# A change to a kernel

A Trainium2 kernel in raw Bass. Each change is traced through the code before it is run; then its result is given, and at the end why.

## The inputs

From the reference program:

~~~python
kernel_name = 'mk_conv_preact_d2_conv_nhwc1024_r4_ba72b6'
~~~

The reference program's inputs, by name, type and shape:

~~~text
x: float32 [8, 16, 16, 256]
L0_conv_w_qkv0: float32 [256, 768]
L0_conv_w_out0: float32 [256, 256]
L0_conv_w_qkv1: float32 [256, 768]
L0_conv_w_out1: float32 [256, 256]
L1_conv_Wq: float32 [256, 256]
L1_conv_bq: float32 [256]
L1_conv_Wk: float32 [256, 256]
L1_conv_bk: float32 [256]
L1_conv_Wv: float32 [256, 256]
L1_conv_bv: float32 [256]
L1_conv_Wo: float32 [256, 256]
L1_conv_bo: float32 [256]
L1_conv_sigma: float32 [1]
~~~

## The kernel

This version passes the check below. Parts that the changes do not touch are left out, as marked.

~~~python
import concourse.bass as bass
from concourse import mybir
from contextlib import ExitStack
FP32 = mybir.dt.float32
FP32R = mybir.dt.float32r
INT32 = mybir.dt.int32
ALU = mybir.AluOpType
ACT = mybir.ActivationFunctionType
AX = mybir.AxisListType
BATCHES, SIDE, DIM = 8, 16, 256
TOKENS = SIDE * SIDE
P = 128
TT = TOKENS // P
CC = DIM // P
# ... lines 15 to 35 left out
def build(nc, x, w_qkv0, w_out0, w_qkv1, w_out1, wq, bq, wk, bk, wv, bv, wo, bo, sigma, out):
    with ExitStack() as ctx:
        def sb(name, shape, dt=FP32):
            return ctx.enter_context(nc.sbuf_tensor(name, shape, dt))
        def sem(name):
            return ctx.enter_context(nc.semaphore(name))
# ... lines 42 to 92 left out
        rstd, nbias = [t[:, 0, :] for t in coef], [t[:, 1, :] for t in coef]
        xn = [sb(f"xn{k}", [P, CC, TOKENS]) for k in range(2)]
# ... lines 95 to 128 left out
        bank = [ctx.enter_context(nc.psum_tensor(f"bank{i}", [P, 512], FP32)) for i in range(8)]
# ... lines 130 to 134 left out
        late_s_bank, late_at_bank, late_pv_bank = [bank[0], bank[2]], bank[0], bank[5]
        last_s_bank, last_at_bank, last_pv_bank = [bank[3], bank[4]], [bank[2], bank[6]], [bank[7], bank[3]]
        o_last = o_even[:, :, :, :].rearrange("p h m a -> p (h m a)").rearrange("p (c n) -> p c n", c=CC)
        t_last, vp_last, at_last, y_last, x1b_last = x_in, x_res, q[:, 0, :, :], q[:, 1, :, :], k_v[:, 0, 0, :, :]
        attn_last, exp_col_last, log_col_last = wl1[:, 0, :, :], wl1[:, 1, :, :], wl1[:, 2, :, :]
        exp_row_last, log_row_last = wl1[:, 3, :, 0:P], wl1[:, 3, :, P:2 * P]
        t_late, vp_late, at_late = [wqkv_in[:, i // CC, i % CC, 0:2 * DIM].rearrange("p (c n) -> p c n", c=CC) for i in range(3)]
        proj_bank, q_bank = [bank[0], bank[2], bank[4], bank[5]], [bank[7], bank[0]]
        norm_bank = [bank[1], bank[6]]
        first_bank = [bank[0], bank[3]]
        fold_bank, values_fold_bank, first_q_bank = bank[7], bank[1], bank[7]
        xt_first = attn
        vp_banks, at_bank, pv_bank = [bank[6], bank[7]], bank[7], bank[1]
        x_loaded, x_half_loaded, stored = sem("x_loaded"), sem("x_half_loaded"), sem("stored")
        w_loaded = [sem(f"w_loaded{i}") for i in range(2)]
        qk_loaded, first_half_ready = sem("qk_loaded"), sem("first_half_ready")
        wout_loaded, l1_loaded, bias_loaded = sem("wout_loaded"), sem("l1_loaded"), sem("bias_loaded")
        iota_done, const_step, consts_ready = sem("iota_done"), sem("const_step"), sem("consts_ready")
        blank_ready = sem("blank_ready")
        head_ready = sem("head_ready")
        w_hi_done, w_split = sem("w_hi_done"), sem("w_split")
        fold_ready, fold_hi_done, fold_split = sem("fold_ready"), sem("fold_hi_done"), sem("fold_split")
        wot_ready, wot_done, bias_step = sem("wot_ready"), sem("wot_done"), sem("bias_step")
        r_split = sem("r_split")
        xt_ready = [sem(f"xt_ready{k}") for k in range(2)]
        norm_step = [sem(f"norm_step{k}") for k in range(2)]
        mv_cleared = sem("mv_cleared")
        var_ready = [sem(f"var_ready{k}") for k in range(2)]
# ... lines 163 to 168 stand in the diff
        kv_proj, kv_taken = sem("kv_proj"), sem("kv_taken")
        v_cleared, v_placed = sem("v_cleared"), [sem(f"v_placed{axis}") for axis in range(2)]
        q_proj, q_taken = sem("q_proj"), sem("q_taken")
        pe_waited = sem("pe_waited")
        kv_ready, o_ready = sem("kv_ready"), sem("o_ready")
        kv_masked, kv_masked_act = sem("kv_masked"), sem("kv_masked_act")
        o_even_done, o_done, ot_ready = sem("o_even_done"), sem("o_done"), sem("ot_ready")
        o_hi_done, o_lo_done = sem("o_hi_done"), sem("o_lo_done")
        y_ready, x1_ready, x1b_ready = sem("y_ready"), sem("x1_ready"), sem("x1b_ready")
        t_ready, t_hi_done, t_lo_done = sem("t_ready"), sem("t_hi_done"), sem("t_lo_done")
        row_done = sem("row_done")
        vp_ready, vp_hi_done, vp_lo_done = sem("vp_ready"), sem("vp_hi_done"), sem("vp_lo_done")
        s_ready, logits_done, max_ready = sem("s_ready"), sem("logits_done"), sem("max_ready")
        exp_done, sums_inverted = sem("exp_done"), sem("sums_inverted")
        soft_step, attn_ready = sem("soft_step"), sem("attn_ready")
        at_ready, at_hi_done, at_lo_done = sem("at_ready"), sem("at_hi_done"), sem("at_lo_done")
        pv_ready, out_ready = sem("pv_ready"), sem("out_ready")
        last_o_taken = sem("last_o_taken")
        late_t_taken, late_v_taken, late_at_taken = sem("late_t_taken"), sem("late_v_taken"), sem("late_at_taken")
        late_max, late_exp, late_inverse, half_stored = sem("late_max"), sem("late_exp"), sem("late_inverse"), sem("half_stored")
        x1_half, last_norm, last_hi, last_split = sem("x1_half"), sem("last_norm"), sem("last_hi"), sem("last_split")
        last_t_ready, last_t_taken, last_v_taken = sem("last_t_ready"), sem("last_t_taken"), sem("last_v_taken")
        last_logits, last_max, last_exp, last_inverse = sem("last_logits"), sem("last_max"), sem("last_exp"), sem("last_inverse")
        last_scaled, last_weights_ready = sem("last_scaled"), sem("last_weights_ready")
        last_at_ready, last_at_taken, last_pv_ready, last_y_ready = (sem("last_at_ready"), sem("last_at_taken"),
                                                                     sem("last_pv_ready"), sem("last_y_ready"))
        x_dram = x.rearrange("b h w d -> b (h w) d")
        out_dram = out.rearrange("b h w d -> b (h w) d")
# ... lines 197 to 257 left out
        def _(pool):
# ... lines 259 to 261 left out
            def turn(b):
# ... lines 263 to 265 left out
                for c in range(CC):
                    pool.tensor_tensor(xt_lo[:, c, :].rearrange("p (w h) -> p w h", w=SIDE), by_axis(xn[0][:, c, :], 0),
# ... lines 268 to 285 left out
            def add_bias(b):
                pool.wait_ge(x1_ready, b + 1)
                pool.wait_ge(out_ready, b)
                for t in range(TT):
                    last = pool.tensor_tensor(x1b[:, t, :], x1[:, t, :], bias_out[:, :], ALU.add)
# ... lines 291 to 299 left out
            def weights(b):
                pool.wait_ge(sums_inverted, b + 1)
                pool.tensor_tensor(attn[:, :, :], exp_col[:, :, :], inv_sum[:, 1, :].unsqueeze(2).broadcast_to([P, TT, TOKENS]), ALU.mult)
                pool.tensor_tensor(row_weights[:, :, :], exp_row[:, :, :], inv_sum[:, 0, :].unsqueeze(2).broadcast_to([P, TT, P]),
                                   ALU.mult).then_inc(soft_step, 1)
                pool.wait_ge(soft_step, b + 1)
                for t in range(TT):
                    own = attn[:, t, t * P:(t + 1) * P]
                    last = pool.tensor_tensor(own, row_weights[:, t, :], own, ALU.add)
# ... lines 309 to 315 left out
            add_bias(0)
            with pool.Fori(1, LAST - 1) as b:
                batch(b, True)
            batch(LAST - 1, False)
            pool.wait_ge(x1_ready, BATCHES)
            for t in range(TT):
                last = pool.tensor_tensor(x1b_last[:, t, :], x1[:, t, :], bias_out[:, :], ALU.add)
            last.then_inc(x1b_ready, 1)
            inverse_root(1, LAST)
            for t in range(TT):
                pool.wait_ge(late_inverse, t + 1)
                pool.tensor_tensor(attn[:, t, :], exp_col[:, t, :], inv_sum[:, 1, t:t + 1].broadcast_to([P, TOKENS]), ALU.mult)
                pool.tensor_tensor(row_weights[:, t, :], exp_row[:, t, :], inv_sum[:, 0, t:t + 1].broadcast_to([P, P]), ALU.mult
                                   ).then_inc(soft_step, 1)
                pool.wait_ge(soft_step, LAST + t)
                own = attn[:, t, t * P:(t + 1) * P]
                last = pool.tensor_tensor(own, row_weights[:, t, :], own, ALU.add)
            last.then_inc(attn_ready, 1)
        @block.scalar
        def _(act):
            act.dma_start(x_in[:, 1, :], x_dram[0, P:TOKENS, :]).then_inc(x_half_loaded, 16)
            act.dma_start(wl1[:, 1, :, :], wk.rearrange("(c p) n -> p c n", p=P)).then_inc(qk_loaded, 16)
            for axis, w in ((1, w_qkv1), (0, w_qkv0)):
                act.dma_start(wqkv_in[:, axis, 1, :], w[P:DIM, :]).then_inc(w_loaded[axis], 16)
            act.dma_start(wl1[:, 2, :, :], wv.rearrange("(c p) n -> p c n", p=P)).then_inc(l1_loaded, 16)
            act.dma_start(wout_in[:, 1, :, :], w_out1.rearrange("(c p) n -> p c n", p=P)).then_inc(wout_loaded, 16)
            def normalise(k, b):
                act.wait_ge(coef_ready[k], b + 1)
# ... lines 344 to 350 stand in the diff
            def take_kv(b, i):
                axis, t = tile_of(i)
                src = proj_bank[i]
                act.wait_ge(kv_proj, TILES * b + i + 1)
                act.activation(k_v[:, axis, t, :, :].rearrange("p i d -> p (i d)"), src[:, :], ACT.Copy).then_inc(kv_taken, 1)
            def place_rest(b):
                act.wait_ge(kv_taken, TILES * (b + 1))
                for s in range(BY_SYNC, SEQS):
                    tokens = slice(s * SIDE, (s + 1) * SIDE)
                    act.dma_start(v_wide[tokens, 0, :, s % NEAR, :], k_v[tokens, 0, :, 1, :]).then_inc(v_placed[0], 16)
            def take_q(b, i, scale=1.0, bank=None):
                act.wait_ge(q_proj, 2 * b + i + 1)
                act.activation(q[:, 1 - i, :, :].rearrange("p c n -> p (c n)"), (bank or q_bank[i])[:, :], ACT.Copy, scale=scale).then_inc(q_taken, 1)
            def mask_kv(b, axis):
                act.wait_ge(kv_ready, 2 * b + 2 - axis)
                for head in range(FOUR // HEAD):
                    own = slice(head % 2 * HEAD, (head % 2 + 1) * HEAD)
                    last = act.activation(kv[axis][:, 1, :, :, :, head // 2, own].rearrange("p t c s e -> p (t c s) e"),
                                          kv_bank[1][:, :].rearrange("p (a e) -> p a e", e=PAIR)[:, :, own], ACT.Copy,
                                          scale=head_scale[:, head:head + 1])
                last.then_inc(kv_masked_act, 1)
            def take_even(b, axis):
                act.wait_ge(o_ready, 2 * b + 2 - axis)
                for r in range(HALVES):
                    src = qkv_bank[r][:, :].rearrange("p (m s a) -> p m s a", m=TT * CC, s=2)
                    act.activation(o_even[:, r, :, :], src[:, :, 0, :], ACT.Copy, scale=parity[:, 0:1]).then_inc(o_even_done, 1)
            def split_o(b, axis, banks=ot_bank):
                act.wait_ge(ot_ready, 2 * b + 2 - axis)
                for c in range(CC):
                    last = act.activation(by_axis(o_hi[:, axis, c, :], axis),
                                          banks[1 - axis][:, c * TOKENS:(c + 1) * TOKENS].rearrange("p (s i) -> p s i", s=SIDE), ACT.Copy)
                last.then_inc(o_hi_done, 1)
# ... lines 383 to 391 left out
            def high_t(b):
                act.wait_ge(t_ready, b + 1)
                for c in range(CC):
                    last = act.activation(t_hi[:, c, :], t_bank[:, c * TOKENS:(c + 1) * TOKENS], ACT.Identity, bias=c1[:, c:c + 1])
                last.then_inc(t_hi_done, 1)
            def high_values(b, t):
                act.wait_ge(vp_ready, TT * b + t + 1)
                act.activation(vp_hi[:, t, :], vp_banks[t][:, 0:DIM], ACT.Copy).then_inc(vp_hi_done, 1)
            def attention(b):
                take_even(b, 1)
                high_t(b - 1)
                high_values(b - 1, 0)
                mask_kv(b, 0)
                high_values(b - 1, 1)
                take_even(b, 0)
                split_o(b, 1)
                take_kv(b + 1, 0)
                take_kv(b + 1, 1)
                split_o(b, 0)
                exponentials(b - 1, 0)
                exponentials(b - 1, 1)
                take_q(b + 1, 0)
            def project(b, far):
                if far:
                    normalise(0, b + 2)
                take_kv(b + 1, 2)
                take_kv(b + 1, 3)
                split_attn(b - 1)
                if not far:
                    place_rest(b + 1)
                take_q(b + 1, 1)
                normalise(1, b)
                mask_kv(b + 1, 1)
            def high_q(axis):
                act.wait_ge(w_loaded[axis], 32)
                act.activation(wqkv_hi[:, axis, :, 0:DIM], wqkv_in[:, axis, :, 0:DIM], ACT.Copy, scale=DIM ** -0.5)
            def high_kv(axis):
                act.activation(wqkv_hi[:, axis, :, DIM:3 * DIM], wqkv_in[:, axis, :, DIM:3 * DIM], ACT.Copy).then_inc(w_hi_done, 1)
            act.wait_ge(const_step, 1)
            act.activation(head_f[:, :], head_i[:, :], ACT.Copy).then_inc(head_ready, 1)
            def normalise_first():
                act.wait_ge(coef_ready[0], 1)
                act.activation(xn[0][:, 0, :], first_bank[0][:, 0:TOKENS], ACT.Identity,
                               bias=nbias[0][:, 0:1], scale=rstd[0][:, 0:1]).then_inc(xn_ready[0], 1)
            def place_first():
                act.wait_ge(v_cleared, 2)
                act.wait_ge(kv_taken, TT)
                for s in range(NEAR):
                    tokens = slice(s * SIDE, (s + 1) * SIDE)
                    act.dma_start(v_wide[tokens, 1, :, s % NEAR, :], k_v[tokens, 1, :, 1, :]).then_inc(v_placed[1], 16)
            def high_out():
                act.wait_ge(wout_loaded, 32)
                act.activation(wout_hi[:, :, :, :].rearrange("p a c n -> p (a c n)"),
                               wout_in[:, :, :, :].rearrange("p a c n -> p (a c n)"), ACT.Copy).then_inc(w_hi_done, 1)
            def high_fold(dst, step, src=y_bank):
                act.wait_ge(fold_ready, step)
                act.activation(dst[:, :, 0:DIM], src[:, :].rearrange("p (c n) -> p c n", c=CC), ACT.Copy).then_inc(fold_hi_done, 1)
            normalise_first()
            high_q(1)
            high_kv(1)
            high_q(0)
            high_kv(0)
            take_kv(0, 0)
            take_kv(0, 1)
            high_fold(g_hi, 1)
            place_first()
            take_kv(0, 2)
            take_kv(0, 3)
            act.wait_ge(kv_taken, TILES)
            for s in range(SEQS - FEW, SEQS):
                tokens = slice(s * SIDE, (s + 1) * SIDE)
                act.dma_start(v_wide[tokens, 0, :, s % NEAR, :], k_v[tokens, 0, :, 1, :]).then_inc(v_placed[0], 16)
            act.wait_ge(consts_ready, 2)
            take_q(0, 0, DIM ** -0.5, first_q_bank)
            mask_kv(0, 1)
            take_q(0, 1, DIM ** -0.5, first_q_bank)
            high_out()
            take_even(0, 1)
            mask_kv(0, 0)
            normalise(0, 1)
            take_even(0, 0)
            split_o(0, 1)
            take_kv(1, 0)
            take_q(1, 0)
            take_kv(1, 1)
            split_o(0, 0)
            take_kv(1, 2)
            normalise(0, 2)
            take_kv(1, 3)
            high_fold(wvo_hi, 3, values_fold_bank)
            mask_kv(1, 1)
            take_q(1, 1)
            normalise(1, 0)
            with act.Fori(1, LAST - 1) as b:
                attention(b)
                project(b, True)
            attention(LAST - 1)
            project(LAST - 1, False)
            take_even(LAST, 1)
            mask_kv(LAST, 0)
            split_o(LAST, 1, [bank[0], None])
            act.wait_ge(t_ready, LAST)
            for c in range(CC):
                last = act.activation(t_late[:, c, :], t_bank[:, c * TOKENS:(c + 1) * TOKENS], ACT.Identity, bias=c1[:, c:c + 1])
            last.then_inc(late_t_taken, 1)
            take_even(LAST, 0)
            act.wait_ge(ot_ready, 2 * BATCHES)
            act.activation(by_axis(o_last[:, 0, :], 0), bank[3][:, 0:TOKENS].rearrange("p (s i) -> p s i", s=SIDE), ACT.Copy
                           ).then_inc(last_o_taken, 1)
            for t in range(TT):
                act.wait_ge(vp_ready, TT * (LAST - 1) + t + 1)
                act.activation(vp_late[:, t, :], vp_banks[t][:, 0:DIM], ACT.Copy).then_inc(late_v_taken, 1)
            act.wait_ge(coef_ready[1], BATCHES)
            act.wait_ge(s_ready, TT * LAST)
            act.activation(xn[1][:, 0, :], last_x_bank[0][:, 0:TOKENS], ACT.Identity, bias=nbias[1][:, 0:1], scale=rstd[1][:, 0:1]
                           ).then_inc(last_norm, 1)
            act.wait_ge(last_norm, 1)
            act.activation(xn_hi[1][:, 0, :], xn[1][:, 0, :], ACT.Copy).then_inc(last_hi, 1)
            def late_exponentials(t):
                act.wait_ge(late_max, t + 1)
                act.activation(exp_row[:, t, :], log_row[:, t, :], ACT.Exp, bias=neg_max[:, 0, t:t + 1], accum_out=exp_sum[:, 0, t:t + 1])
                act.activation(exp_col[:, t, :], log_col[:, t, :], ACT.Exp, bias=neg_max[:, 1, t:t + 1], accum_out=exp_sum[:, 1, t:t + 1]
                               ).then_inc(late_exp, 1)
            def take_last_values(t):
# ... lines 516 to 540 left out
        def _(dve):
# ... lines 542 to 560 left out
            def statistics(k, b, banks=None):
                banks = banks or [norm_bank[k]] * CC
                dve.wait_ge(xt_ready[k], b + 1)
                for c in range(CC):
                    last = dve.bn_stats(moments[k][:, c, :], banks[c][:, c * TOKENS:(c + 1) * TOKENS])
                last.then_inc(norm_step[k], 1)
                dve.wait_ge(norm_step[k], STEPS * b + 1)
                dve.memset(gate[:, :], 0.0)
                for c in range(CC):
                    last = dve.bn_aggr(mv[k][:, :, c], moments[k][:, c, :])
                last.then_inc(norm_step[k], 1)
            def group_variance(k, b):
                dve.wait_ge(norm_step[k], STEPS * b + 2)
                dve.transpose(turned_mv[k][:, 0:2, :], mv[k][:, :, :]).then_inc(norm_step[k], 1)
                dve.wait_ge(norm_step[k], STEPS * b + 3)
                dve.tensor_reduce(group_sum[k][:, :], turned_mv[k][:, 0, :].rearrange("p (g i) -> p g i", g=GROUPS), AX.X, ALU.add
                                  ).then_inc(norm_step[k], 1)
                dve.wait_ge(norm_step[k], STEPS * b + 4)
                dve.scalar_tensor_tensor(off_mean[k][:, :].rearrange("p (g i) -> p g i", g=GROUPS),
                                         group_sum[k][:, :].unsqueeze(2).broadcast_to([P, GROUPS, GROUP]), 1.0 / GROUP,
                                         turned_mv[k][:, 0, :].rearrange("p (g i) -> p g i", g=GROUPS), ALU.mult, ALU.subtract
                                         ).then_inc(norm_step[k], 1)
                dve.wait_ge(norm_step[k], STEPS * b + 5)
                dve.tensor_tensor(turned_mv[k][:, 2, :], off_mean[k][:, :], off_mean[k][:, :], ALU.mult).then_inc(norm_step[k], 1)
                dve.wait_ge(norm_step[k], STEPS * b + 6)
                dve.tensor_reduce(square_sum[k][:, :], turned_mv[k][:, 1:3, :].rearrange("p s (g i) -> p g s i", g=GROUPS), AX.XY, ALU.add
                                  ).then_inc(norm_step[k], 1)
                dve.wait_ge(norm_step[k], STEPS * b + 7)
                dve.tensor_scalar(var_eps[k][:, :], square_sum[k][:, :], 1.0 / GROUP, EPS, ALU.mult, ALU.add).then_inc(var_ready[k], 1)
            def coefficients(k, b):
                dve.wait_ge(rstd_ready[k], b + 1)
                dve.scalar_tensor_tensor(rstd_nbias[k][:, 1, :], group_sum[k][:, :], -1.0 / GROUP, rstd_nbias[k][:, 0, :], ALU.mult, ALU.mult
                                         ).then_inc(norm_step[k], 1)
# ... lines 594 to 601 stand in the diff
            def mask_kv(b, axis):
                dve.wait_ge(kv_ready, 2 * b + 2 - axis)
                for pair in range(2):
                    last = dve.tensor_tensor(kv[axis][:, 0, :, :, :, pair, :].rearrange("p t c s e -> p (t c s) e"),
                                             kv_bank[0][:, :].rearrange("p (a e) -> p a e", e=PAIR),
                                             block_mask[:, pair * PAIR:(pair + 1) * PAIR].unsqueeze(1).broadcast_to([P, TT * CC * NEAR, PAIR]),
                                             ALU.mult)
                last.then_inc(kv_masked, 1)
            def take_odd(b, axis):
                for r in range(HALVES):
                    dve.wait_ge(o_even_done, 4 * b + 2 * (1 - axis) + r + 1)
                    src = qkv_bank[r][:, :].rearrange("p (m s a) -> p m s a", m=TT * CC, s=2)
                    last = dve.scalar_tensor_tensor(
                        o_tok[:, axis, :, :].rearrange("p t (c h a) -> p (t c) h a", c=CC, h=HALVES)[:, :, r, :],
                        src[:, :, 1, :], parity[:, 1:2], o_even[:, r, :, :], ALU.mult, ALU.add)
                last.then_inc(o_done, 1)
            def split_o(b, axis, banks=ot_bank):
                dve.wait_ge(o_hi_done, 2 * b + 2 - axis)
                for c in range(CC):
                    last = dve.tensor_tensor(by_axis(o_lo[:, axis, c, :], axis),
                                             banks[1 - axis][:, c * TOKENS:(c + 1) * TOKENS].rearrange("p (s i) -> p s i", s=SIDE),
                                             by_axis(o_hi[:, axis, c, :].bitcast(FP32), axis), ALU.subtract)
                last.then_inc(o_lo_done, 1)
            def logits(b, t, s_bank):
                dve.wait_ge(row_done, TT * (b + 1))
                dve.wait_ge(s_ready, TT * (b + 1))
                dve.scalar_tensor_tensor(log_row[:, t, :], s_bank[:, t * TOKENS + t * P:t * TOKENS + (t + 1) * P],
                                         row_term[:, t:t + 1], row_mask[:, :], ALU.add, ALU.add)
                dve.scalar_tensor_tensor(log_col[:, t, :], s_bank[:, t * TOKENS:(t + 1) * TOKENS],
                                         row_term[:, t:t + 1], col_mask[:, t, :], ALU.add, ALU.add).then_inc(logits_done, 1)
# ... lines 632 to 639 left out
            def final_sum(b, src=pv_bank):
# ... lines 641 to 643 left out
                dve.tensor_tensor(y_out[:, :, :].rearrange("p t d -> p (t d)"), src[:, :],
                                  x1b[:, :, :].rearrange("p t d -> p (t d)"), ALU.add).then_inc(out_ready, 1)
# ... lines 646 to 648 left out
            def low_t(b):
                dve.wait_ge(t_hi_done, b + 1)
                for c in range(CC):
                    last = dve.scalar_tensor_tensor(t_lo[:, c, :], t_bank[:, c * TOKENS:(c + 1) * TOKENS], c1[:, c:c + 1],
                                                    t_hi[:, c, :].bitcast(FP32), ALU.add, ALU.subtract)
                last.then_inc(t_lo_done, 1)
            def low_values(b, t):
                dve.wait_ge(vp_hi_done, TT * b + t + 1)
                dve.tensor_scalar(row_term[:, t:t + 1], vp_banks[t][:, DIM:DIM + 1], s0[:, :], None, ALU.add).then_inc(row_done, 1)
                dve.tensor_tensor(vp_lo[:, t, :], vp_banks[t][:, 0:DIM], vp_hi[:, t, :].bitcast(FP32), ALU.subtract
                                  ).then_inc(vp_lo_done, 1)
            def attention(b, far):
                take_odd(b, 1)
                low_t(b - 1)
                low_values(b - 1, 0)
                mask_kv(b, 0)
                low_values(b - 1, 1)
                logits(b - 1, 0, y_bank)
                logits(b - 1, 1, y_bank)
                take_odd(b, 0)
                split_o(b, 1)
                maxima(b - 1)
                if far:
                    statistics(0, b + 2)
                split_o(b, 0)
                if far:
                    group_variance(0, b + 2)
            def add_residual(b):
                dve.wait_ge(y_ready, b + 1)
                dve.wait_ge(res_loaded, 16 * (b + 1))
                dve.wait_ge(x1b_ready, b)
                dve.tensor_tensor(x1[:, :, :].rearrange("p t d -> p (t d)"), y_bank[:, :],
                                  x_res[:, :, :].rearrange("p t d -> p (t d)"), ALU.add).then_inc(x1_ready, 1)
            def project(b, far):
                invert_sums(b - 1)
                add_residual(b)
                if far:
                    coefficients(0, b + 2)
                statistics(1, b)
# ... lines 688 to 693 stand in the diff
                if far:
                    dve.wait_ge(q_proj, 2 * (b + 1) + 1)
                    split_xn(0, b + 2)
            def low_qkv(axis):
                dve.wait_ge(w_hi_done, 2 - axis)
                dve.scalar_tensor_tensor(wqkv_lo[:, axis, :, 0:DIM], wqkv_in[:, axis, :, 0:DIM], DIM ** -0.5,
                                         wqkv_hi[:, axis, :, 0:DIM].bitcast(FP32), ALU.mult, ALU.subtract)
                dve.tensor_tensor(wqkv_lo[:, axis, :, DIM:3 * DIM], wqkv_in[:, axis, :, DIM:3 * DIM],
                                  wqkv_hi[:, axis, :, DIM:3 * DIM].bitcast(FP32), ALU.subtract).then_inc(w_split, 1)
            def low_out():
                dve.wait_ge(w_hi_done, 3)
                dve.tensor_tensor(wout_lo[:, :, :, :].rearrange("p a c n -> p (a c n)"), wout_in[:, :, :, :].rearrange("p a c n -> p (a c n)"),
                                  wout_hi[:, :, :, :].rearrange("p a c n -> p (a c n)").bitcast(FP32), ALU.subtract).then_inc(w_split, 1)
            def low_fold(lo, hi, step, src=y_bank):
                dve.wait_ge(fold_hi_done, step)
                dve.tensor_tensor(lo[:, :, 0:DIM], src[:, :].rearrange("p (c n) -> p c n", c=CC),
                                  hi[:, :, 0:DIM].bitcast(FP32), ALU.subtract).then_inc(fold_split, 1)
            def take_wo():
                dve.wait_ge(wot_ready, 1)
                dve.tensor_copy(wo_t[:, :, :].rearrange("p c n -> p (c n)"), y_bank[:, :]).then_inc(wot_done, 1)
            def take_columns():
                dve.wait_ge(fold_ready, 2)
                const(dve.tensor_copy(r_col[:, :], fold_bank[:, DIM:DIM + CC]))
                dve.tensor_copy(c1[:, :], fold_bank[:, DIM + CC:DIM + 2 * CC]).then_inc(bias_step, 1)
                dve.tensor_copy(s0[:, :], fold_bank[:, DIM + 2 * CC:DIM + 2 * CC + 1]).then_inc(bias_step, 1)
                dve.tensor_tensor(bias_out[:, :], fold_bank[:, 0:DIM], bo_row[:, :], ALU.add).then_inc(bias_step, 1)
            def low_values_weights():
                dve.tensor_copy(wvo_hi[:, :, DIM:WIDE], r_col[:, :].unsqueeze(2).broadcast_to([P, CC, WIDE - DIM])).then_inc(r_split, 1)
# ... lines 722 to 725 left out
            def make_mask(i):
# ... lines 727 to 729 left out
                dve.tensor_tensor(dist, dist, dist, ALU.mult)
                const(dve.tensor_scalar(outside, ji[:, across, 0:width], same, -FAR, ALU.not_equal, ALU.mult))
                const(dve.scalar_tensor_tensor(mask, dist, neg_gw[:, :], outside, ALU.mult, ALU.add))
# ... lines 733 to 740 left out
            dve.tensor_scalar(parity[:, 0:1], parity[:, 1:2], -1.0, 1.0, ALU.mult, ALU.add).then_inc(consts_ready, 1)
            coefficients(0, 0)
            dve.wait_ge(coef_ready[0], 1)
            dve.tensor_scalar(xn[0][:, 1, :], first_bank[1][:, TOKENS:2 * TOKENS], rstd[0][:, 1:2], nbias[0][:, 1:2],
                              ALU.mult, ALU.add).then_inc(first_half_ready, 1)
            dve.wait_ge(first_half_ready, 1)
            dve.wait_ge(xn_ready[0], 1)
            for c in (1, 0):
                last = dve.tensor_copy(xt_first[:, c, :].rearrange("p (w h) -> p w h", w=SIDE), by_axis(xn[0][:, c, :], 0))
            last.then_inc(turned, 1)
            low_qkv(1)
            low_qkv(0)
            low_fold(g_lo, g_hi, 1)
            dve.wait_ge(bias_loaded, 5 * 16)
            dve.memset(scratch[:, 0, 0:P], 1.0).then_inc(bias_step, 1)
            dve.wait_ge(bias_step, 1)
            for c in range(CC):
                dve.tensor_scalar(bq_rep[:, c, :], scratch[:, 0, 0:P], bias_in[:, 0, c:c + 1], None, ALU.mult)
                last = dve.tensor_scalar(bv2_rep[:, c, :], scratch[:, 0, 0:P], bias_in[:, 2, c:c + 1], 2.0, ALU.mult, ALU.mult)
            last.then_inc(bias_step, 1)
            dve.wait_ge(bias_step, 2)
            const(dve.tensor_tensor(neg_gw[:, :], sig[:, :], sig[:, :], ALU.mult))
            const(dve.tensor_scalar(neg_gw[:, :], neg_gw[:, :], -2.0, None, ALU.mult))
            dve.reciprocal(neg_gw[:, :], neg_gw[:, :])
            for t in range(TT):
                last = dve.tensor_scalar(hcol[:, t:t + 1], pi[:, 1:2], float(t * SIDE // TT), None, ALU.add)
            const(last)
            masks = [(row_mask[:, :], P, 2, pi[:, 2:3], 1, pi[:, 1:2])]
            masks += [(col_mask[:, t, :], TOKENS, 1, hcol[:, t:t + 1], 2, pi[:, 2:3]) for t in range(TT)]
            make_mask(0)
            take_wo()
            make_mask(1)
            mask_kv(0, 1)
            statistics(0, 1)
            group_variance(0, 1)
            take_odd(0, 1)
            mask_kv(0, 0)
            coefficients(0, 1)
            split_xn(0, 1)
            take_odd(0, 0)
# ... lines 781 to 789 stand in the diff
            split_xn(0, 2)
            statistics(1, 0)
# ... lines 792 to 797 stand in the diff
            with dve.Fori(1, LAST - 1) as b:
                attention(b, True)
                project(b, True)
            attention(LAST - 1, False)
            project(LAST - 1, False)
            take_odd(LAST, 1)
            mask_kv(LAST, 0)
            split_o(LAST, 1, [bank[0], None])
            take_odd(LAST, 0)
            dve.wait_ge(ot_ready, 2 * BATCHES)
            dve.tensor_copy(by_axis(o_last[:, 1, :], 0), bank[4][:, TOKENS:2 * TOKENS].rearrange("p (s i) -> p s i", s=SIDE)
                            ).then_inc(last_o_taken, 1)
            def late_row_term(t):
                dve.wait_ge(late_v_taken, t + 1)
                dve.tensor_scalar(row_term[:, t:t + 1], vp_banks[t][:, DIM:DIM + 1], s0[:, :], None, ALU.add).then_inc(row_done, 1)
            def late_logits(t):
                dve.wait_ge(row_done, TT * (LAST - 1) + t + 1)
                dve.wait_ge(s_ready, TT * (LAST - 1) + t + 1)
                s_part = late_s_bank[t][:, t * TOKENS:(t + 1) * TOKENS]
                dve.scalar_tensor_tensor(log_row[:, t, :], s_part[:, t * P:(t + 1) * P], row_term[:, t:t + 1], row_mask[:, :], ALU.add, ALU.add)
                dve.scalar_tensor_tensor(log_col[:, t, :], s_part, row_term[:, t:t + 1], col_mask[:, t, :], ALU.add, ALU.add
                                         ).then_inc(logits_done, 1)
            def late_maxima(t):
                dve.wait_ge(logits_done, TT * (LAST - 1) + t + 1)
                dve.tensor_reduce(neg_max[:, 0, t:t + 1], log_row[:, t, :], AX.X, ALU.max, negate=True)
                dve.tensor_reduce(neg_max[:, 1, t:t + 1], log_col[:, t, :], AX.X, ALU.max, negate=True).then_inc(late_max, 1)
            def late_invert(t):
                dve.wait_ge(late_exp, t + 1)
                dve.reciprocal(inv_sum[:, :, t], exp_sum[:, :, t]).then_inc(late_inverse, 1)
            late_row_term(0)
            dve.wait_ge(y_ready, BATCHES)
            dve.wait_ge(res_loaded, 16 * BATCHES)
            dve.wait_ge(x1b_ready, LAST)
            for t, done in ((0, x1_half), (1, x1_ready)):
                dve.tensor_tensor(x1[:, t, :], last_y_bank[:, t * DIM:(t + 1) * DIM], x_res[:, t, :], ALU.add).then_inc(done, 1)
            statistics(1, LAST, last_x_bank)
# ... lines 834 to 840 stand in the diff
                              ALU.mult, ALU.add).then_inc(last_split, 1)
            dve.wait_ge(last_split, 1)
            dve.tensor_copy(xn_hi[1][:, 1, :], xn[1][:, 1, :]).then_inc(last_split, 1)
            dve.wait_ge(last_split, 2)
# ... lines 845 to 850 stand in the diff
            dve.wait_ge(last_t_ready, 2)
            dve.tensor_scalar(t_last[:, 1, :], last_t_bank[1][:, TOKENS:2 * TOKENS], c1[:, 1:2], None, ALU.add).then_inc(last_t_taken, 1)
            late_maxima(1)
            def last_logits_of(t):
                dve.wait_ge(last_v_taken, t + 1)
                dve.tensor_scalar(row_term[:, t:t + 1], vp_banks[t][:, DIM:DIM + 1], s0[:, :], None, ALU.add).then_inc(row_done, 1)
                dve.wait_ge(row_done, TT * LAST + t + 1)
                dve.wait_ge(s_ready, TT * LAST + t + 1)
                s_part = last_s_bank[t][:, 0:TOKENS]
                dve.scalar_tensor_tensor(log_row_last[:, t, :], s_part[:, t * P:(t + 1) * P], row_term[:, t:t + 1], row_mask[:, :],
                                         ALU.add, ALU.add).then_inc(last_logits, 1)
                dve.scalar_tensor_tensor(log_col_last[:, t, :], s_part, row_term[:, t:t + 1], col_mask[:, t, :],
                                         ALU.add, ALU.add).then_inc(last_logits, 1)
                dve.wait_ge(last_logits, 2 * t + 1)
                dve.tensor_reduce(neg_max_last[:, 0, t:t + 1], log_row_last[:, t, :], AX.X, ALU.max, negate=True)
                dve.wait_ge(last_logits, 2 * t + 2)
                dve.tensor_reduce(neg_max_last[:, 1, t:t + 1], log_col_last[:, t, :], AX.X, ALU.max, negate=True).then_inc(last_max, 1)
            last_logits_of(0)
            late_invert(1)
            last_logits_of(1)
            for t in range(TT):
                dve.wait_ge(last_exp, t + 1)
                dve.reciprocal(inv_sum_last[:, :, t], exp_sum_last[:, :, t]).then_inc(last_inverse, 1)
                dve.wait_ge(last_inverse, t + 1)
                dve.tensor_scalar(attn_last[:, t, :], exp_col_last[:, t, :], inv_sum_last[:, 1, t:t + 1], None, ALU.mult).then_inc(last_scaled, 1)
                dve.wait_ge(last_scaled, t + 1)
                own = attn_last[:, t, t * P:(t + 1) * P]
                dve.scalar_tensor_tensor(own, exp_row_last[:, t, :], inv_sum_last[:, 0, t:t + 1], own, ALU.mult, ALU.add
                                         ).then_inc(last_weights_ready, 1)
            def last_sum(t):
                dve.wait_ge(x1b_ready, BATCHES)
                dve.wait_ge(last_pv_ready, t + 1)
                dve.tensor_tensor(y_last[:, t, :], last_pv_bank[t][:, 0:DIM], x1b_last[:, t, :], ALU.add).then_inc(last_y_ready, 1)
# ... lines 884 to 887 left out
        def _(pe):
# ... lines 889 to 900 left out
            def keep_busy(count, source=ident, dst=bank[5]):
                for i in range(count):
                    pe.matmul(dst[:, (i % 4) * P:(i % 4 + 1) * P], source[:, 0:P], source[:, 0:P], start=True, stop=True)
# ... lines 904 to 1028 left out
            def fold_values(m):
                pe.wait_ge(xn_ready[0], 3)
# ... lines 1031 to 1035 left out
            def transpose_x(b):
                pe.wait_ge(x_loaded, 16 * (b + 1))
                transpose_tokens(x_in, norm_bank[0]).then_inc(xt_ready[0], 1)
# ... lines 1039 to 1060 left out
            def transpose_x1(b):
                pe.wait_ge(x1_ready, b + 1)
                transpose_tokens(x1, norm_bank[1]).then_inc(xt_ready[1], 1)
            def project(b, far):
# ... lines 1065 to 1072 left out
                if far:
                    pe.wait_ge(xn_ready[0], b + 3)
# ... lines 1075 to 1088 left out
            def fold_g(m, e):
                return pe.matmul(y_bank[:, m * DIM:(m + 1) * DIM], wl1[:, 0, e, m * P:(m + 1) * P], wl1[:, 1, e, :],
                                 start=(e == 0), stop=(e == CC - 1))
            def first_kv(i):
                axis, t = tile_of(i)
                x_first = xt_first if axis == 0 else xn[0]
                if i == 0:
                    pe.wait_ge(w_loaded[1], 32)
                    pe.wait_ge(xn_ready[0], 1)
                    pe.wait_ge(first_half_ready, 1)
                if i == TT:
                    pe.wait_ge(w_loaded[0], 32)
                    pe.wait_ge(turned, 1)
                plain(proj_bank[i][:, :], [(x_first[:, c, t * P:(t + 1) * P], wqkv_in[:, axis, c, DIM:3 * DIM]) for c in range(CC)]
                      ).then_inc(kv_proj, 1)
            def first_q(i):
                axis = 1 - i
                x_first = xt_first if axis == 0 else xn[0]
                for m in range(CC):
                    last = plain(first_q_bank[:, m * TOKENS:(m + 1) * TOKENS],
                                 [(wqkv_in[:, axis, c, m * P:(m + 1) * P], x_first[:, c, :]) for c in range(CC)])
                last.then_inc(q_proj, 1)
            pe.wait_ge(blank_ready, 1)
            keep_busy(5, scratch[:, 1, :])
            transpose_first()
            keep_busy(6)
            pe.wait_ge(qk_loaded, 2 * 16)
            for m in range(CC):
# ... lines 1117 to 1122 stand in the diff
            first_q(0)
            key_value(0, 1)
            pe.wait_ge(q_taken, 1)
            first_q(1)
            transpose_x(1)
            queries(0, 1)
            pe.wait_ge(bias_step, 2)
            pe.wait_ge(q_taken, 2)
            fold_columns(0, 0, 1)
            key_value(0, 0)
            fold_columns(1, 1, 0)
            fold_scalar()
            queries(0, 0)
            transpose_output(0, 1)
            fold_row()
            pe.wait_ge(w_split, 1)
            project_kv(1, 0)
            pe.wait_ge(bias_step, 5)
            project_q(1, 0)
            pe.wait_ge(o_lo_done, 1)
            project_kv(1, 1)
            transpose_output(0, 0)
            transpose_x(2)
            pe.wait_ge(w_split, 3)
            pe.wait_ge(fold_split, 1)
            project_out(0, 1)
            project_kv(1, 2)
            project_out(0, 0)
# ... lines 1151 to 1168 left out
            def plain_scores(t, t_plain, dst):
                for c in range(CC):
                    last = pe.matmul(dst, t_plain[:, c, t * P:(t + 1) * P], xn[1][:, c, :], start=(c == 0), stop=(c == CC - 1))
# ... lines 1172 to 1208 left out
            keep_busy(8)
# ... lines 1210 to 1238 left out
            keep_busy(4)
# ... lines 1240 to 1244 left out
            keep_busy(2)
# ... lines 1246 to 1274 left out
~~~

## The check

Each version is built for the chip and then run in the instruction-level simulator with its race detector on. The run must end, and the outputs must be finite and agree with the reference within bounds. A version can fail by a data race, a semaphore race, a deadlock, NaN or inf, wrong values, a read of memory that it has not written, or a refusal by the build. The simulator fills memory that was never written with NaN and refuses most reads of bytes that still belong to an earlier tile. The race detector takes semaphore waits and drains, with what follows from them, as order. Queue order serves between TensorE's matmuls and transposes, except in the row-tile case below; on another engine it does not order a compute instruction's write after an earlier compute instruction's read, whatever the distance. It also counts as data races, when nothing orders them, two engines on one PSUM bank and 32-partition quadrant, reads included; two matmuls from different row tiles of one tiling mode into one bank and quadrant; and two Pool instructions in which different Q7 cores both read or both write the same 16 partitions, the cores being counted from each operand's start partition. A wait on an engine's compute instruction covers its earlier compute instructions. Most reads of SBUF or PSUM bytes last written under another tensor's name are refused, padding included.

## Change 1, to the kernel above

~~~diff
--- before.py
+++ after.py
@@ -163,6 +163,7 @@
         rstd_ready = [sem(f"rstd_ready{k}") for k in range(2)]
         coef_ready = [sem(f"coef_ready{k}") for k in range(2)]
         xn_ready = [sem(f"xn_ready{k}") for k in range(2)]
+        xn_second_half = sem("xn_second_half")
         xn_hi_done = [sem(f"xn_hi_done{k}") for k in range(2)]
         xn_split = [sem(f"xn_split{k}") for k in range(2)]
         res_loaded, turned = sem("res_loaded"), sem("turned")
@@ -344,7 +345,7 @@
                 act.wait_ge(xn_split[k], b - 1 if k == 0 else b)
                 if k == 0:
                     act.wait_ge(turned, b)
-                for c in range(CC):
+                for c in range(CC if k == 0 else 1):
                     last = act.activation(xn[k][:, c, :], norm_bank[k][:, c * TOKENS:(c + 1) * TOKENS], ACT.Identity,
                                           bias=nbias[k][:, c:c + 1], scale=rstd[k][:, c:c + 1])
                 last.then_inc(xn_ready[k], 1)
@@ -594,8 +595,14 @@
                 dve.wait_ge(norm_step[k], STEPS * b + STEPS)
                 dve.transpose(coef[k][:, :, :], rstd_nbias[k][:, :, :].unsqueeze(3).broadcast_to([P, 2, GROUPS, GROUP])
                               ).then_inc(coef_ready[k], 1)
+            def normalise_second_half(b):
+                dve.wait_ge(coef_ready[1], b + 1)
+                dve.tensor_scalar(xn[1][:, 1, :], norm_bank[1][:, TOKENS:2 * TOKENS], rstd[1][:, 1:2], nbias[1][:, 1:2],
+                                  ALU.mult, ALU.add).then_inc(xn_second_half, 1)
             def split_xn(k, b):
                 dve.wait_ge(xn_ready[k], b + 1)
+                if k == 1:
+                    dve.wait_ge(xn_second_half, b + 1)
                 dve.tensor_copy(xn_hi[k][:, :, :], xn[k][:, :, :]).then_inc(xn_hi_done[k], 1)
                 dve.wait_ge(xn_hi_done[k], b if k == 0 else b + 1)
                 dve.tensor_tensor(xn_lo[k][:, :, :], xn[k][:, :, :], xn_hi[k][:, :, :].bitcast(FP32), ALU.subtract).then_inc(xn_split[k], 1)
@@ -688,6 +695,7 @@
                 group_variance(1, b)
                 split_attn(b - 1)
                 coefficients(1, b)
+                normalise_second_half(b)
                 mask_kv(b + 1, 1)
                 split_xn(1, b)
                 final_sum(b - 1)
@@ -781,9 +789,9 @@
             take_columns()
             split_o(0, 1)
             low_out()
+            split_o(0, 0)
             statistics(0, 2)
             group_variance(0, 2)
-            split_o(0, 0)
             coefficients(0, 2)
             add_residual(0)
             dve.wait_ge(kv_proj, TILES + TT)
@@ -792,6 +800,7 @@
             group_variance(1, 0)
             make_mask(2)
             coefficients(1, 0)
+            normalise_second_half(0)
             low_values_weights()
             mask_kv(1, 1)
             split_xn(1, 0)
@@ -834,7 +843,6 @@
             group_variance(1, LAST)
             late_logits(0)
             coefficients(1, LAST)
-            late_maxima(0)
             dve.wait_ge(coef_ready[1], BATCHES)
             dve.wait_ge(s_ready, TT * LAST)
             dve.tensor_scalar(xn[1][:, 1, :], last_x_bank[1][:, TOKENS:2 * TOKENS], rstd[1][:, 1:2], nbias[1][:, 1:2],
@@ -845,6 +853,7 @@
             dve.tensor_tensor(xn_lo[1][:, 1, :], xn[1][:, 1, :], xn_hi[1][:, 1, :].bitcast(FP32), ALU.subtract).then_inc(last_split, 1)
             dve.wait_ge(last_hi, 1)
             dve.tensor_tensor(xn_lo[1][:, 0, :], xn[1][:, 0, :], xn_hi[1][:, 0, :].bitcast(FP32), ALU.subtract).then_inc(last_split, 1)
+            late_maxima(0)
             late_row_term(1)
             late_logits(1)
             late_invert(0)
@@ -1117,6 +1126,7 @@
                 for e in range(CC):
                     last = fold_g(m, e)
             last.then_inc(fold_ready, 1)
+            keep_busy(8)
             for i in range(TILES):
                 first_kv(i)
             transpose_wo()
~~~

### Trace

1. Hunks in order.
 - New semaphore `xn_second_half`.
 - ACT `normalise`: for k = 1 only c = 0 is written, from `norm_bank[1]`.
 - DVE gains `normalise_second_half(b)`: reads `norm_bank[1][:, 256:512]`, writes `xn[1][:, 1, :]`. `split_xn(1, b)` waits for it.
 - DVE `project` and the prologue call it after `coefficients(1, ...)`.
 - DVE prologue: `split_o(0, 0)` moves before `statistics(0, 2)`.
 - DVE tail: `late_maxima(0)` moves after the last xn split.
 - PE: `keep_busy(8)` added before `first_kv`, into bank[5].

2. Semaphore counts. `xn_second_half` is incremented once per call: b = 0 in the prologue, 1 to LAST-2 in the loop, LAST-1 in the last `project`. `split_xn(1, b)` waits for b+1 after the matching call on the same queue, so b = 0 needs 1, b = 3 needs 4, b = LAST-1 = 6 needs 7. The LAST batch does not use `split_xn(1, ...)` in the printed lines. `xn_ready[1]` is still incremented once per `normalise(1, b)`. No count is starved.

3. Operands of the new instruction. `tensor_scalar` reads one PSUM tensor, two [P, 1] SBUF scalars of one dtype (FP32), and writes SBUF. VectorE may read PSUM. `dve.wait_ge(coef_ready[1], b + 1)` covers the transpose that wrote `coef[1]`, whose slices are `rstd[1]` and `nbias[1]`. The operands are legal and written.

4. Overwriting `xn[1][:, 1, :]` while an older reader runs: does anything hold it? The printed reader for b-1 is `split_xn(1, b-1)` on the same DVE. Queue order alone does not order that write after the read. At b = 1, though, ACT's `normalise(1, 0)` comes before its loop, and its later waits on `xn_split[1]` guard only ACT's half. For DVE's half, `normalise_second_half(b)` waits for `coef_ready[1]` b+1 from DVE's own transpose, which comes after `split_xn(1, b-1)`, and a wait on an engine's compute instruction covers its earlier ones. This closes.

5. Bank sharing: can ACT and DVE touch bank[6] together? `norm_bank = [bank[1], bank[6]]`. For b = 0:
 - ACT: `act.wait_ge(coef_ready[1], 1)`, `xn_split[1]` >= 0, then a read of bank[6] columns 0:256 on 128 partitions.
 - DVE: `dve.wait_ge(coef_ready[1], 1)`, then a read of bank[6] columns 256:512 on the same partitions.
 Both start from the same increment. The Trainium skill's PSUM page counts two engines on one bank and quadrant as a collision, disjoint columns and read against read included.

6. Does a wait order the pair? DVE's wait for `xn_ready[1]` stands in `split_xn`, after its read, so ACT's read is not put first. In the other direction ACT would need something DVE signals after its read. `xn_second_half` is waited on only by DVE, and `xn_split[1]` is asked only for b, which the previous batch supplied. ACT's preceding `take_q(1, 1)` waits for `q_proj` 4 from PE. Whether PE waited there on `r_split` or `kv_masked` is in left-out lines.

7. Same pair at a middle trip, b = 3. DVE: `coefficients(1, 3)`, `normalise_second_half(3)`, `mask_kv(4, 1)`, `split_xn(1, 3)`. ACT: `take_q(4, 1)`, `normalise(1, 3)` with `coef_ready[1]` >= 4 and `xn_split[1]` >= 3, then `mask_kv(4, 1)`. The `xn_split[1]` value 3 comes from batch 2, and no printed wait covers DVE's batch-3 read. The last `project(6, False)` has the same shape. By contrast, the existing divided normalisations use two banks: `first_bank = [bank[0], bank[3]]`, and `last_x_bank[0]` against `last_x_bank[1]`. The new one divides a single bank, so the conflict remains.

8. Moved `split_o(0, 0)`. It needs `o_hi_done` 2, hence ACT's `split_o(0, 0)`, hence `ot_ready` 2. PE gives that in `transpose_output(0, 0)`, before `transpose_x(2)`, after `o_lo_done` 1 and `bias_step` 5, which DVE supplied earlier by `split_o(0, 1)` and `take_columns()`. No cycle appears.

9. Moved `late_maxima(0)`. Before it DVE waits for `last_hi` 1. ACT issues that after waits on `coef_ready[1]` and `s_ready`, and before `late_exponentials` is defined or run, so it does not need `late_max`. `logits_done` is still waited on inside the function, and `log_row[:, 0, :]` is untouched between, since `late_logits(1)` follows. This closes.

10. `keep_busy(8)` writes bank[5] from `ident`, as the earlier `keep_busy(6)` did. bank[5] is next `proj_bank[3]`, written by PE with a fresh start at `first_kv(3)`, and its ACT reader waits for `kv_proj` 4. TensorE queue order serves between the matmuls.

11. Weighing. The deciding fault is ACT and DVE both reading bank[6] after the same `coef_ready[1]` increment, with only an unseen PE wait able to separate them. No hang or wrong count was found to be met earlier. The forecast is a reported data race on the PSUM bank, first at b = 0 or in the loop.

Verdict before the run: it fails with a data race (chance of passing: 5 in 100).

### Result

The version failed with a data race.

~~~text
PsumBankConflict: PSUM bank conflict (core 0): Activation READ(bank6) and the earlier DVE READ(bank6) both use PSUM bank 6, partitions 0-31, and nothing orders them: the earlier instruction is DVE instruction #122 and engine Activation is only synchronized with DVE instructions through #121.
Prior Instruction I-808 : DVE TensorScalarPtr wait:S[coef_ready1]>=1 out=[dt.float32@xn1_set+256:[[512, 128], [1, 256]]] in=[dt.float32@bank6_set+256:[[512, 128], [1, 256]], dt.float32@coef1_set+1:[[64, 128], [1, 1]], dt.float32@coef1_set+33:[[64, 128], [1, 1]]] op0=AluOpType.mult reverse0=False op1=AluOpType.add reverse1=False apply_transpose=False is_tensor_scalar_addr=False is_scalar_tensor_tensor=False is_tensor_tensor_scan=False negate_second_output=False  update:S[xn_second_half]++1
Current Instruction I-383 : ACT Activation wait:S[xn_split1]>=0 out=[dt.float32@xn1_set:[[512, 128], [1, 256]]] in=[dt.float32@bank6_set:[[512, 128], [1, 256]], dt.float32@coef1_set+32:[[64, 128], [1, 1]], dt.float32@coef1_set:[[64, 128], [1, 1]], 0] func=ActivationFunctionType.Identity  update:S[xn_ready1]++1
~~~

## Trying a fix

Steps 5 to 7 found this fault. I-808 is `normalise_second_half(0)`, DVE #122; I-383 is ACT's half of `normalise(1, 0)`, synchronized only through #121, the `coef_ready[1]` signal. This repair orders bank 6's two readers. ACT waiting second also preserves waits downstream of ACT.

~~~diff
--- before.py
+++ after.py
@@ -346,4 +346,6 @@
                 if k == 0:
                     act.wait_ge(turned, b)
+                else:
+                    act.wait_ge(xn_second_half, b + 1)
                 for c in range(CC if k == 0 else 1):
                     last = act.activation(xn[k][:, c, :], norm_bank[k][:, c * TOKENS:(c + 1) * TOKENS], ACT.Identity,
~~~

ACT now reads bank 6 after DVE's increment b + 1 in every trip. DVE reaches that read straight after `coefficients(1, b)` and needs nothing new from ACT, so no cycle arises. Later increments follow DVE's own wait in `split_xn`. Any PE wait covering ACT's read now also covers DVE's. The remaining risk lies in lines that are left out. Chance of passing: 88 in 100.

The patched version passed the check.

The run confirms that `xn_second_half`, waited on by ACT, puts ACT's read of bank 6 behind DVE's, with no deadlock or later race reported; it was not run on a chip. The patch cures the fault and keeps the divided normalisation. It gives up the overlap of the two halves: ACT's instruction now waits until DVE's has finished. No race on DVE's overwrite was reported.

## Why change 1 failed

The deciding rule is in the check and the Trainium skill's PSUM page: two engines need an order on one bank and quadrant, reads and disjoint columns included. Before the change ACT alone normalised both halves, and its wait on `coef_ready[1]` put it after DVE's `statistics` reads.

A chip could be harmed too: the skill page reports measured ScalarE-read with VectorE-read collisions, error 1004 and mostly wrong data when the reads overlap. This kernel on a chip: not run.

The trace in hindsight. The trace's forecast was right, and steps 5 and 6 decided it. The message settles step 6's doubt over left-out PE lines, since nothing orders the pair, and fixes step 11's "first at b = 0 or in the loop" at b = 0: the printed wait is `xn_split1 >= 0`. Step 4 closed on DVE's own wait for `coef_ready[1]`. The patched version still writes `xn[1][:, 1, :]` on DVE at the same place, with no new wait before it, and no race there was reported. Steps 8 to 10 concern edits that the patched version keeps, and it passed with them.

To carry over. When work on a PSUM tile is divided between two engines, look up whether the parts share a bank and quadrant. If they do, find a wait, or a chain of waits, that puts one engine's access after the other's, because a common start signal orders neither, even for two reads of disjoint columns.
